# A change to a kernel

A Trainium2 kernel in Tile. Each change is traced through the code before it is run; then its result is given, and at the end why.

## The reference

~~~python
import numpy as np
import jax
import jax.numpy as jnp
def _softmax(x, axis=-1):
    return jax.nn.softmax(x, axis=axis)
def _gelu(x):
    return jax.nn.gelu(x, approximate=True)
def _silu(x):
    return jax.nn.silu(x)
def _sigmoid(x):
    return jax.nn.sigmoid(x)
def _layernorm(x, axis=-1, eps=1e-05):
    m = jnp.mean(x, axis=axis, keepdims=True)
    v = jnp.var(x, axis=axis, keepdims=True)
    return (x - m) / jnp.sqrt(v + eps)
def _scatter_add(tgt, idx, src, axis=0):
    return tgt.at[idx].add(src)
def _segment_sum(src, seg, n):
    return jax.ops.segment_sum(src, seg, n)
kernel_name = 'mk_cond_resid_d1_seqx_r4_d36b50'
def setup_inputs(seed: int=0):
    np.random.seed(seed)
    _w = jnp.asarray
    def _rec_inputs():
        import jax
        import jax.numpy as jnp
        _rk = jax.random.key(seed)
        x = -0.0005207 + 1.001 * jax.random.normal(jax.random.fold_in(_rk, 1), (8, 512, 256), jnp.float32)
        _lenS = 512 - jax.random.randint(jax.random.fold_in(_rk, 7), (8,), 0, max(1, 512 // 4) + 1, jnp.int32)
        _lenS2 = 512 - jax.random.randint(jax.random.fold_in(_rk, 8), (8,), 0, max(1, 512 // 4) + 1, jnp.int32)
        fside_Bx8_0 = jax.random.uniform(jax.random.fold_in(_rk, 11), (8, 8), jnp.float32, 0.0, 0.556406)
        condB_sharedgateprob = jax.random.uniform(jax.random.fold_in(_rk, 12), (8,), jnp.float32, 0.0, 0.794948)
        return (x, fside_Bx8_0, condB_sharedgateprob)
    x, fside_Bx8_0, condB_sharedgateprob = _rec_inputs()
    def _L0_cond_setup():
        import jax, jax.numpy as jnp
        import numpy as np
        E, B, S, D, F = (8, 2, 256, 256, 1024)
        key = jax.random.key(seed)
        ks = jax.random.split(key, 9)
        sc_d = 1.0 / np.sqrt(D)
        sc_f = 1.0 / np.sqrt(F)
        hidden_states = jax.random.normal(ks[0], (B, S, D), dtype=jnp.float32)
        gating_probs = jax.nn.softmax(jax.random.normal(ks[1], (B, E), dtype=jnp.float32), axis=-1)
        shared_gate_prob = jax.nn.sigmoid(jax.random.normal(ks[2], (B, 1), dtype=jnp.float32))
        Wg = jax.random.normal(ks[3], (E, D, F), dtype=jnp.float32) * sc_d
        Wu = jax.random.normal(ks[4], (E, D, F), dtype=jnp.float32) * sc_d
        Wd = jax.random.normal(ks[5], (E, F, D), dtype=jnp.float32) * sc_f
        Sg = jax.random.normal(ks[6], (D, F), dtype=jnp.float32) * sc_d
        Su = jax.random.normal(ks[7], (D, F), dtype=jnp.float32) * sc_d
        Sd = jax.random.normal(ks[8], (F, D), dtype=jnp.float32) * sc_f
        return {'hidden_states': hidden_states, 'gating_probs': gating_probs, 'shared_gate_prob': shared_gate_prob, 'Wg': Wg, 'Wu': Wu, 'Wd': Wd, 'Sg': Sg, 'Su': Su, 'Sd': Sd}
    _L0_cond_all = _L0_cond_setup()
    _L0_cond_in = {k: v for k, v in _L0_cond_all.items() if k in ('Wg', 'Wu', 'Wd', 'Sg', 'Su', 'Sd')}
    del _L0_cond_all
    return {'x': x, 'fside_Bx8_0': fside_Bx8_0, 'condB_sharedgateprob': condB_sharedgateprob, 'L0_cond_Wg': _L0_cond_in['Wg'], 'L0_cond_Wu': _L0_cond_in['Wu'], 'L0_cond_Wd': _L0_cond_in['Wd'], 'L0_cond_Sg': _L0_cond_in['Sg'], 'L0_cond_Su': _L0_cond_in['Su'], 'L0_cond_Sd': _L0_cond_in['Sd']}
def reference(x, fside_Bx8_0, condB_sharedgateprob, L0_cond_Wg, L0_cond_Wu, L0_cond_Wd, L0_cond_Sg, L0_cond_Su, L0_cond_Sd):
    import jax
    import jax.numpy as jnp
    def _L0_cond_ref(hidden_states, gating_probs, shared_gate_prob, Wg, Wu, Wd, Sg, Su, Sd):
        import jax, jax.numpy as jnp
        import numpy as np
        E, B, S, D, F = (8, 2, 256, 256, 1024)
        h = hidden_states
        g = jnp.einsum('bsd,edf->ebsf', h, Wg)
        u = jnp.einsum('bsd,edf->ebsf', h, Wu)
        expert_outs = jnp.einsum('ebsf,efd->ebsd', jax.nn.silu(g) * u, Wd)
        expert_output = jnp.einsum('be,ebsd->bsd', gating_probs, expert_outs)
        shared = jnp.einsum('bsf,fd->bsd', jax.nn.silu(h @ Sg) * (h @ Su), Sd)
        sg = shared_gate_prob[:, :, None]
        return (1.0 - sg) * expert_output + sg * shared
    x = x + _L0_cond_ref(x, fside_Bx8_0, condB_sharedgateprob[:, None], L0_cond_Wg, L0_cond_Wu, L0_cond_Wd, L0_cond_Sg, L0_cond_Su, L0_cond_Sd)
    return x
~~~

## The kernel

This version passes the check below.

~~~python
from contextlib import ExitStack
import concourse.bass as bass
import concourse.tile as tile
from concourse import mybir
from concourse.bass import ts
from concourse.masks import make_identity
from concourse._compat import with_exitstack
F32 = mybir.dt.float32
AF = mybir.ActivationFunctionType
ALU = mybir.AluOpType
PSUM = bass.MemoryType.PSUM
@with_exitstack
def kernel_body(
    ctx: ExitStack,
    tc: tile.TileContext,
    x: bass.AP,
    gates: bass.AP,
    shared_gate: bass.AP,
    Wg: bass.AP,
    Wu: bass.AP,
    Wd: bass.AP,
    Sg: bass.AP,
    Su: bass.AP,
    Sd: bass.AP,
    out: bass.AP,
):
    nc = tc.nc
    B, S, D = x.shape
    E, _, F = Wg.shape
    P = 128
    NT = S // P
    NE = E + 1
    NI = 4
    GRP = F // (NI * P)
    NH = B // NI
    CI = (0.0, 1.0, -1.0, 2.0)
    PAIRS = ((1, 0), (0, 2), (3, 0), (1, 2), (3, 1), (3, 2))
    STARRED = 3
    OWN = (0, 1, 2, 3)
    const = ctx.enter_context(tc.tile_pool(name="const", bufs=1))
    wpool = ctx.enter_context(tc.tile_pool(name="w", bufs=5))
    atpool = ctx.enter_context(tc.tile_pool(name="at", bufs=3))
    upool = ctx.enter_context(tc.tile_pool(name="u", bufs=3))
    xpool = ctx.enter_context(tc.tile_pool(name="xp", bufs=4))
    vpool = ctx.enter_context(tc.tile_pool(name="v", bufs=3))
    bpool = ctx.enter_context(tc.tile_pool(name="b", bufs=2))
    ppool = ctx.enter_context(tc.tile_pool(name="p", bufs=6))
    ddpool = ctx.enter_context(tc.tile_pool(name="dd", bufs=8))
    hpool = ctx.enter_context(tc.tile_pool(name="h", bufs=11))
    sumpool = ctx.enter_context(tc.tile_pool(name="sum", bufs=8))
    tpool = ctx.enter_context(tc.tile_pool(name="t", bufs=2))
    apool = ctx.enter_context(tc.tile_pool(name="ap", bufs=1))
    zpool = ctx.enter_context(tc.tile_pool(name="z", bufs=6))
    spool = ctx.enter_context(tc.tile_pool(name="s", bufs=4))
    dpool = ctx.enter_context(tc.tile_pool(name="d", bufs=2))
    iopool = ctx.enter_context(tc.tile_pool(name="io", bufs=2))
    dram = ctx.enter_context(
        tc.tile_pool(name="dram", bufs=1, space=bass.MemoryType.DRAM)
    )
    ps_g = ctx.enter_context(tc.tile_pool(name="ps_g", bufs=3, space=PSUM))
    ps_o = ctx.enter_context(tc.tile_pool(name="ps_o", bufs=1, space=PSUM))
    ident = const.tile([P, P], F32, name="ident")
    make_identity(nc, ident)
    gp = nc.gpsimd
    ve = nc.vector
    paced = [False]
    def behind_in_order(ins, name):
        tc.add_manual_dep(
            ins.ins, name,
            mybir.DependencyInfo(
                mybir.DependencyClass.NoSync, mybir.DependencyReason.DATA
            ),
        )
    def transfer(to, at):
        ins = nc.sync.dma_start(to, at)
        if paced[0]:
            traced = reversed(nc.cur_bb.bb.instructions)
            product = next(i for i in traced if i.engine == mybir.EngineType.PE)
            behind_in_order(ins, product.name)
    def weights(e):
        return (Wg[e], Wu[e], Wd[e]) if e < E else (Sg, Su, Sd)
    coef = const.tile([P, NE, B], F32, name="coef")
    gt = const.tile([P, B, E], F32, name="gt")
    sgt = const.tile([P, B], F32, name="sgt")
    def load_gates():
        nc.scalar.dma_start(
            gt.rearrange("p b e -> p (b e)"),
            gates.rearrange("b e -> (b e)").partition_broadcast(P),
        )
        nc.scalar.dma_start(sgt, shared_gate.partition_broadcast(P))
    def make_coef():
        rest = const.tile([P, B], F32, name="rest")
        gp.tensor_scalar(rest, sgt, -1.0, 1.0, ALU.mult, ALU.add)
        for e in range(E):
            gp.tensor_tensor(coef[:, e, :], gt[:, :, e], rest, ALU.mult)
        gp.tensor_copy(coef[:, E, :], sgt)
    scratch = {}
    back = {}
    xhub = {}
    xdram = {}
    turned = [False, False]
    po_next = [0]
    held = [False, False]
    def new_po(name, turns=False):
        k = po_next[0]
        if held[k]:
            k = 1 - k
        if not turns:
            po_next[0] = 1 - k
        return ps_o.tile([P, S], F32, tag=f"po{k}", name=name), k
    def turn(bank, blocks):
        for t, block in enumerate(blocks):
            nc.tensor.transpose(bank[:, ts(t, P)], block, ident)
    def load_rows(pool, tag, b):
        rows = []
        for c in range(2):
            if pool is not iopool:
                t = pool.tile([P, 2, D], F32, tag=tag, name=f"xin{b}_{c}")
            elif c == 0:
                both = pool.tile([P, NT, D], F32, tag=tag, name=f"xin{b}")
            if pool is iopool:
                t = both[:, 2 * c : 2 * c + 2]
            transfer(
                t, x[b].rearrange("(p t) d -> p t d", t=NT)[:, 2 * c : 2 * c + 2, :]
            )
            rows.append(t)
        return rows
    def squares(a, b, q):
        return a[b].rearrange("s (k q d) -> q s k d", k=2, d=32)[q]
    waiting = []
    def next_square():
        if waiting:
            transfer(*waiting.pop(0))
    def all_squares():
        while waiting:
            next_square()
    def load_turned(to, b):
        at = x[b].rearrange("(c r t) d -> r t c d", r=32, t=NT)
        for k in (1, 0):
            for q in range(4):
                waiting.append((
                    to[k][ts(q, 32)].rearrange("r (t c d) -> r t c d", t=NT, d=32),
                    at[:, :, :, ts(4 * k + q, 32)],
                ))
    def first_products(u, rows):
        xt = xhub[0, 0] = xpool.tile([P, 2, S], F32, tag="x", name="x0_0")
        banks = []
        for k in range(2):
            pt, n = new_po(f"ptx0_0_{k}")
            turned[n] = True
            banks.append(pt)
        for m in range(2):
            u.bank[0, 0, m] = new_bank(u, m, "c00")
        def half(t, c):
            return t.rearrange("d (l t h) -> d l t h", l=4, h=32)[:, :, 2 * c : 2 * c + 2]
        def bring(c, k):
            at = banks[k].rearrange("d (l t h) -> d t h l", l=4, h=32)
            for t in range(2):
                nc.tensor.transpose(at[:, 2 * c + t], rows[c][:, t, ts(k, P)], ident)
            (nc.scalar.copy if k else ve.tensor_copy)(half(xt[:, k], c), half(banks[k], c))
        def product(c, m):
            nc.tensor.matmul(
                half(u.bank[0, 0, m], c), u.raw[0][:, m, 0], half(xt[:, 0], c),
                start=c == 0, stop=True, skip_group_check=True,
            )
        bring(0, 0)
        bring(0, 1)
        product(0, 0)
        bring(1, 0)
        product(0, 1)
        bring(1, 1)
        product(1, 0)
        product(1, 1)
    def turn_x(h, rows):
        for i in range(1, NI):
            xt = xpool.tile([P, 2, S], F32, tag="x", name=f"x{h}_{i}")
            for n_, k in enumerate((1, 0)):
                pt, n = new_po(f"ptx{h}_{i}_{k}")
                at = pt.rearrange("d (l t h) -> d t h l", l=4, h=32)
                for t in range(NT):
                    nc.tensor.transpose(at[:, t], rows[i][t // 2][:, t % 2, ts(k, P)], ident)
                turned[n] = True
                if k == 1:
                    nc.scalar.copy(xt[:, 1], pt)
                else:
                    ve.scalar_tensor_tensor(
                        xt[:, 0], xt[:, 1], -CI[i], pt, ALU.mult, ALU.add
                    )
                if n_ == 1:
                    xhub[h, i] = xt
                yield
    def prepare(h):
        def tile_of(name):
            return iopool.tile([P, 2, S], F32, tag="io", name=f"{name}{h}")
        for i in range(NI):
            to = xdram[h, i] = dram.tile([P, 2, S], F32, tag=f"xd{h}_{i}", name=f"xd{h}_{i}")
            rows = [
                zpool.tile([P, S], F32, tag="z", name=f"xin{i}_{k}_{h}") for k in range(2)
            ]
            load_turned(rows, NI * h + i)
            yield
            yield
            all_squares()
            both = tile_of(f"xt{i}_")
            for k in (1, 0):
                ve.transpose(both[:, k], rows[k])
                if k == 0 and CI[i] != 0.0:
                    ve.scalar_tensor_tensor(
                        both[:, 0], both[:, 1], -CI[i], both[:, 0], ALU.mult, ALU.add
                    )
                yield
            yield
            for k in (1, 0):
                transfer(to[:, k], both[:, k])
            yield
        for p, (i, j) in enumerate(PAIRS):
            d = CI[i] - CI[j]
            to = dram.tile([P, 3, S], F32, tag=f"xs{h}_{p}", name=f"xs{h}_{p}")
            at = {}
            for n in (i, j):
                at[n] = tile_of(f"f{p}_{n}_")
                transfer(at[n], xdram[h, n])
            yield
            yield
            v, B_i, B_j = at[i][:, 0], at[i][:, 1], at[j][:, 1]
            gp.tensor_tensor(v, v, at[j][:, 0], ALU.subtract)
            yield
            for B_n in (B_j, B_i):
                if d != 1.0:
                    gp.tensor_scalar(B_n, B_n, d, 0.0, ALU.mult, ALU.add)
                gp.tensor_tensor(B_n, v, B_n, ALU.add)
                yield
            yield
            yield
            for k, made in enumerate((v, B_j, B_i)):
                transfer(to[:, k], made)
            scratch[h, p] = to
            yield
    def load_x(h, i):
        xhub[h, i] = xpool.tile([P, 2, S], F32, tag="x", name=f"x{h}_{i}")
        transfer(xhub[h, i], xdram[h, i])
    def x_difference(u, p):
        i, j = PAIRS[p]
        v = vpool.tile([P, S], F32, tag="v", name=f"v{u.name}_{p}")
        if (u.h, p) not in scratch:
            ins = ve.tensor_sub(v, xhub[u.h, i][:, 0], xhub[u.h, j][:, 0])
            if p >= 2:
                behind_in_order(ins, u.latest.ins.name)
        else:
            transfer(v, scratch[u.h, p][:, 0])
        u.V[p] = v
    def x_sums(u, p):
        i, j = PAIRS[p]
        v = u.V[p]
        b = bpool.tile([P, 2, S], F32, tag="b", name=f"b{u.name}_{p}")
        if (u.h, p) not in scratch:
            d = CI[i] - CI[j]
            B_i, B_j = xhub[u.h, i][:, 1], xhub[u.h, j][:, 1]
            if d == 1.0:
                made = [ve.tensor_add(b[:, 0], v, B_j)]
                gp.tensor_tensor(b[:, 1], v, B_i, ALU.add)
            else:
                made = [
                    ve.scalar_tensor_tensor(b[:, k], B_n, d, v, ALU.mult, ALU.add)
                    for k, B_n in enumerate((B_j, B_i))
                ]
            for ins in made if p else ():
                behind_in_order(ins, u.latest.ins.name)
            scratch[u.h, p] = dram.tile(
                [P, 3, S], F32, tag=f"xs{u.h}_{p}", name=f"xs{u.h}_{p}"
            )
            u.store.append((scratch[u.h, p], v, b))
        else:
            transfer(b, scratch[u.h, p][:, 1:3])
        u.VB[p] = b
    def store_forms(u):
        for to, v, b in u.store:
            transfer(to[:, 0], v)
            transfer(to[:, 1:3], b)
        u.store = []
    def touch_banks():
        banks = [
            pool.tile([P, S], F32, tag=tag, name=f"touch{tag}{k}")
            for pool, tag, n in ((ps_g, "g0", 3), (ps_g, "g1", 3), (ps_o, "po0", 1), (ps_o, "po1", 1))
            for k in range(n)
        ]
        zero = zpool.tile([P, 2 * S], mybir.dt.bfloat16, tag="z", name="zero")[:, :S]
        ve.memset(zero, 0.0)
        warm = const.tile([P, 1], F32, name="warm")
        nc.scalar.activation(warm, ident[:, 0:1], AF.Silu)
        for bank in banks:
            nc.tensor.matmul(bank, zero[:, 0:P], zero, start=True, stop=True)
    class Unit:
        pass
    units = []
    for h in range(NH):
        for e in range(NE):
            for g in range(GRP):
                u = Unit()
                u.n, u.h, u.e, u.g = len(units), h, e, g
                u.opens = e == 0 and g == 0
                u.closes = e == NE - 1 and g == GRP - 1
                u.name = f"{h}_{e}_{g}"
                u.raw, u.at, u.U, u.W, u.V, u.VB = {}, {}, {}, {}, {}, {}
                u.Ps, u.Ds, u.f, u.bank, u.h_ = {}, {}, {}, {}, {}
                u.sg, u.rows, u.cols, u.X, u.store = {}, {}, {}, {}, []
                u.sums = []
                u.ad, u.Ud, u.Wd, u.form = {}, {}, {}, {}
                units.append(u)
    def load_w(u, i, queue=transfer):
        if i not in u.raw:
            u.raw[i] = wpool.tile([P, 2, 2, P], F32, tag="w", name=f"w{u.name}_{i}")
        t = u.raw[i]
        known = (u.e, u.g, "at", i) in forms
        for m in range(2):
            block = weights(u.e)[m][:, ts(NI * u.g + i, P)]
            if known:
                queue(t[:, m, 0], block[0:P])
            else:
                queue(t[:, m], block.rearrange("(k p) f -> p k f", p=P))
        if known:
            queue(t[:, :, 1], forms[u.e, u.g, "at", i])
    forms = {}
    def keep_form(u, name, p, tile_):
        if u.h:
            return
        at = dram.tile(
            list(tile_.shape), F32, tag=f"f{name}{u.name}{p}", name=f"f{name}{u.name}_{p}"
        )
        forms[u.e, u.g, name, p] = at
        lag = 10 if name in ("ad", "Ud") else 4
        made.append((clock[0] + lag, at, tile_))
        made.sort(key=lambda m: m[0])
    made = []
    clock = [0]
    def store_made():
        clock[0] += 1
        while made and made[0][0] <= clock[0]:
            _, to, tile_ = made.pop(0)
            transfer(to, tile_)
    def known_form(u, name, p, tile_):
        if u.h == 0 or (u.e, u.g, name, p) not in forms:
            return False
        transfer(tile_, forms[u.e, u.g, name, p])
        return True
    def make_at(u, i):
        raw = u.raw[i]
        if CI[i] == 0.0 or u.h:
            u.at[i] = raw[:, :, 1]
            return
        t = atpool.tile([P, 2, P], F32, tag="at", name=f"at{u.name}_{i}")
        at_of(t, CI[i], raw[:, :, 0], raw[:, :, 1])
        u.at[i] = t
        keep_form(u, "at", i, t)
    def at_of(t, c, a, A):
        if c == -1.0:
            gp.tensor_tensor(t, A, a, ALU.subtract)
        else:
            gp.tensor_tensor(t, a, A, ALU.add)
            if c == 2.0:
                gp.tensor_tensor(t, t, a, ALU.add)
    def scale(U, d):
        if d != 1.0:
            gp.tensor_scalar(U, U, 1.0 / d, 0.0, ALU.mult, ALU.add)
    def w_difference(u, p):
        i, j = PAIRS[p]
        U = upool.tile([P, 2, P], F32, tag="u", name=f"u{u.name}_{p}")
        u.U[p] = U
        if not known_form(u, "U", p, U):
            gp.tensor_tensor(U, u.at[i], u.at[j], ALU.subtract)
            scale(U, CI[i] - CI[j])
            keep_form(u, "U", p, U)
    def w_sums(u, p):
        i, j = PAIRS[p]
        W = bpool.tile([P, 2, 2, P], F32, tag="wb", name=f"wb{u.name}_{p}", bufs=3)
        u.W[p] = W
        if known_form(u, "W", p, W):
            return
        gp.tensor_tensor(W[:, 0], u.U[p], u.raw[i][:, :, 0], ALU.subtract)
        gp.tensor_tensor(W[:, 1], u.raw[j][:, :, 0], u.U[p], ALU.subtract)
        keep_form(u, "W", p, W)
    def load_d(u):
        t = dpool.tile([P, NI, D], F32, tag="wd", name=f"wd{u.name}")
        r0 = NI * u.g * P
        transfer(
            t, weights(u.e)[2][r0 : r0 + NI * P].rearrange("(c p) d -> p c d", p=P)
        )
        u.raw_d = t
    def make_ad(u):
        a, A = u.raw_d[:, :, 0:P], u.raw_d[:, :, P : 2 * P]
        t = dpool.tile([P, NI - 1, P], F32, tag="ad", name=f"ad{u.name}")
        known = known_form(u, "ad", 0, t)
        for i in range(NI):
            u.ad[i] = A[:, i]
            if CI[i] != 0.0:
                u.ad[i] = t[:, i - 1]
                if not known:
                    at_of(u.ad[i], CI[i], a[:, i], A[:, i])
        if known:
            return
        keep_form(u, "ad", 0, t)
    def d_difference(u, p):
        i, j = PAIRS[p]
        lo, hi = min(i, j), max(i, j)
        made = u.form[p] = upool.tile(
            [P, 3, P], F32, tag="ud", name=f"ud{u.name}_{p}", bufs=6
        )
        u.Ud[p] = made[:, 0]
        u.Wd[p] = {lo: made[:, 1], hi: made[:, 2]}
        if known_form(u, "Ud", p, made):
            return
        gp.tensor_tensor(u.Ud[p], u.ad[i], u.ad[j], ALU.subtract)
        scale(u.Ud[p], CI[i] - CI[j])
    def d_sums(u, p):
        if u.h and (u.e, u.g, "Ud", p) in forms:
            return
        i, j = PAIRS[p]
        lo, hi = min(i, j), max(i, j)
        gp.tensor_tensor(
            u.form[p][:, 1:3],
            u.Ud[p].unsqueeze(1).to_broadcast([P, 2, P]),
            u.raw_d[:, lo : hi + 1 : hi - lo, 0:P],
            ALU.subtract,
        )
        keep_form(u, "Ud", p, u.form[p])
    def new_bank(u, m, name, spare=False):
        if spare and u.n == 0:
            turned[m] = False
            return ps_o.tile([P, S], F32, tag=f"po{m}", name=f"{name}{m}_{u.name}")
        return ps_g.tile([P, S], F32, tag=f"g{m}", name=f"{name}{m}_{u.name}")
    def finish(u, m, i, j, bank):
        if m == 0:
            s = spool.tile([P, S], F32, tag="sg", name=f"sg{i}{j}_{u.name}")
            nc.scalar.activation(s, bank, AF.Silu)
            u.sg[i, j] = s
        else:
            b = NI * u.h + j
            t = hpool.tile([P, S], F32, tag="h", name=f"h{i}{j}_{u.name}")
            u.latest = ve.scalar_tensor_tensor(
                t, u.sg[i, j], coef[:, u.e, b : b + 1], bank, ALU.mult, ALU.mult
            )
            u.h_[i, j] = t
    def P_step(u, i, m):
        if (i, i, m) not in u.bank:
            bank = u.bank[i, i, m] = new_bank(u, m, f"c{i}{i}", i == 3)
            nc.tensor.matmul(
                bank, u.raw[i][:, m, 0], xhub[u.h, i][:, 0], start=True, stop=True
            )
        bank = u.bank[i, i, m]
        if i < 3:
            t = ppool.tile([P, S], F32, tag="p", name=f"P{i}{m}_{u.name}")
            nc.scalar.copy(t, bank)
            u.Ps[i, m] = t
        for p, (k, j) in enumerate(PAIRS):
            if max(k, j) == i:
                o = u.Ps[min(k, j), m]
                t = o
                if i < 3:
                    t = zpool.tile([P, S], F32, tag="z", name=f"f{k}{j}{m}_{u.name}")
                if k == i:
                    ve.tensor_sub(t, o, bank)
                else:
                    ve.tensor_sub(t, bank, o)
                u.f[p, m] = t
    def Q_step(u, i, m):
        bank = u.bank[i, i, m]
        nc.tensor.matmul(
            bank, u.at[i][:, m], xhub[u.h, i][:, 1],
            start=False, stop=True, skip_group_check=True,
        )
        t = ddpool.tile([P, S], F32, tag="dd", name=f"D{i}{m}_{u.name}")
        u.Ds[i, m] = t
        if u.n == 0 and m == 1:
            nc.scalar.copy(t, bank)
        finish(u, m, i, i, bank)
        if u.n or m == 0:
            nc.scalar.copy(t, bank)
    def seed(u, p, ms=(0, 1)):
        i, j = PAIRS[p]
        for m in ms:
            u.bank[j, i, m] = new_bank(u, m, f"c{j}{i}")
            nc.scalar.copy(u.bank[j, i, m], u.f[p, m])
    def R1_step(u, p, m):
        i, j = PAIRS[p]
        bank = u.bank[j, i, m]
        nc.tensor.matmul(
            bank, u.U[p][:, m], u.V[p], start=False, stop=True, skip_group_check=True
        )
        other = new_bank(u, m, f"c{i}{j}")
        u.bank[i, j, m] = other
        u.latest = ve.tensor_sub(other, u.Ds[j, m], bank)
    def R_step(u, p, m, r):
        i, j = PAIRS[p] if r == 0 else PAIRS[p][::-1]
        bank = u.bank[i, j, m]
        nc.tensor.matmul(
            bank, u.W[p][:, r, m], u.VB[p][:, r],
            start=False, stop=True, skip_group_check=True,
        )
        if r == 1:
            u.latest = ve.tensor_add(bank, bank, u.Ds[j, m])
        finish(u, m, i, j, bank)
    def h_sums(u, p):
        i, j = PAIRS[p]
        if not starred(u, p):
            return
        u.X[p] = tpool.tile([P, S], F32, tag="t", name=f"X{p}_{u.name}")
        ve.tensor_sub(u.X[p], u.h_[j, i], u.h_[i, j])
        for k, l in ((i, j), (j, i)):
            for which, n in (("rows", k), ("cols", l)):
                u.sums.append((which, n, (k, l)))
    def add_sum(u):
        which, n, at = u.sums.pop(0)
        sums = getattr(u, which)
        first = n not in sums
        if first:
            sums[n] = sumpool.tile([P, S], F32, tag="sum", name=f"{which}{n}_{u.name}")
        gp.tensor_tensor(sums[n], u.h_[n, n] if first else sums[n], u.h_[at], ALU.add)
    def flush_sums(u, which, n):
        while any(w == which and k == n for w, k, _ in u.sums):
            add_sum(u)
    def starred(u, p):
        return u.n + 1 < len(units) or p < STARRED
    def closes(u, p):
        return ending(u) and starred(u, p) or u.n + 2 == len(units) and p >= STARRED
    def ending(u):
        return u.closes and u.h + 1 == NH
    kept = {}
    tied = {}
    def keep(u, acc, *keys):
        for key in keys:
            if key in acc:
                kept[key] = dram.tile(
                    [P, S], F32, tag=f"kept{key[0]}{key[1]}", name=f"kept{key[0]}{key[1]}"
                )
                transfer(kept[key], acc[key])
    def down(u, acc):
        opened = u.closes and u.h + 1 < NH
        def tile_of(key):
            acc[key] = apool.tile(
                [P, S], F32, tag=f"acc{key[0]}{key[1]}", name=f"acc{key[0]}{key[1]}_{u.h}"
            )
            return acc[key]
        def put(key, bank, s):
            if key not in acc:
                if s == 1.0:
                    nc.scalar.copy(tile_of(key), bank)
                else:
                    nc.scalar.mul(tile_of(key), bank, s)
            elif s == 1.0:
                ve.tensor_add(acc[key], bank, acc[key])
            elif s == -1.0:
                ve.tensor_sub(acc[key], acc[key], bank)
            else:
                ve.scalar_tensor_tensor(acc[key], bank, s, acc[key], ALU.mult, ALU.add)
        def seeded(key, w, b):
            po, k = new_po(f"{key[0]}{key[1]}_{u.name}")
            full = key in acc and not turned[k]
            turned[k] = False
            if full:
                nc.scalar.copy(po, acc[key])
            nc.tensor.matmul(
                po, w, b, start=not full, stop=True, skip_group_check=full
            )
            return po, full
        def carried(key, w, b):
            po, full = seeded(key, w, b)
            if full:
                nc.scalar.copy(acc[key], po)
            else:
                put(key, po, 1.0)
            return po if full else acc[key]
        def single(key, w, b):
            po, k = new_po(f"{key[0]}{key[1]}_{u.name}")
            turned[k] = False
            nc.tensor.matmul(po, w, b, start=True, stop=True)
            return po, k
        late = []
        def close_late():
            while late:
                p, i, j, d = late.pop(0)
                V = acc["V", p]
                if d == 1.0:
                    gp.tensor_tensor(acc["b", i], acc["b", i], V, ALU.add)
                    gp.tensor_tensor(acc["b", j], acc["b", j], V, ALU.subtract)
                else:
                    put(("b", i), V, 1.0)
                    put(("b", j), V, -1.0)
        def pair(p):
            i, j = PAIRS[p]
            d = CI[i] - CI[j]
            A, k = single(("r", p), u.Wd[p][i], u.h_[i, j])
            put(("B", j), A, d)
            held[k] = True
            close_late()
            yield
            args = u.Wd[p][j], u.h_[j, i]
            if p in OWN and not closes(u, p):
                carried(("S", p), *args)
            else:
                if p in OWN:
                    o, full = seeded(("S", p), *args)
                    if not full:
                        ve.tensor_add(o, o, acc["S", p])
                else:
                    o, _ = single(("s", p), *args)
                put(("B", i), o, -d)
                put(("V", p), o, -1.0)
            yield
            nc.tensor.matmul(
                A, u.Ud[p], u.X[p], start=False, stop=True, skip_group_check=True
            )
            put(("V", p), A, 1.0)
            if closes(u, p):
                late.append((p, i, j, d))
            held[k] = False
            po_next[0] = 1 - k
            if opened:
                keep(u, acc, ("V", p), ("S", p))
            yield
        if u.n == 0:
            order = (0, 1, 2, 3, 4, 5, "p0", "q0", "q1", "p1", "q2", "p2", "q3", "p3")
        elif u.n + 1 < len(units):
            order = (0, 1, 2, 3, 4, "p0", "q0", 5, "q1", "p1", "q2", "p2", "q3", "p3")
        else:
            order = (0, 1, 2, "q1", "q2", "p1", "q0", "p2", "p0", "q3", "p3")
        done = {}
        for what in order:
            if isinstance(what, int):
                yield from pair(what)
                continue
            close_late()
            i = int(what[1])
            if what[0] == "p":
                flush_sums(u, "rows", i)
                done[what] = carried(("b", i), u.raw_d[:, i, 0:P], u.rows[i])
            else:
                flush_sums(u, "cols", i)
                po, _ = single(("q", i), u.ad[i], u.cols[i])
                put(("B", i), po, 1.0)
                done[what] = po
            if opened:
                keep(u, acc, ("b" if what[0] == "p" else "B", i))
            if ending(u) and f"p{i}" in done and f"q{i}" in done:
                if CI[i] != 0.0:
                    put(("B", i), done[f"p{i}"], -CI[i])
                    tied["closing"] = nc.cur_bb.bb.instructions[-1].name
                for r in (0, 1):
                    ends[u.h, i, r] = acc["bB"[r], i]
            yield
    def load_back(h, i):
        if (h, i) not in back:
            xr = iopool.tile([P, S // 32, 2, 32], F32, tag="io", name=f"xr{h}_{i}")
            for q in range(4):
                waiting.append((xr[ts(q, 32)], squares(x, NI * h + i, q)))
            back[h, i] = xr
        return back[h, i]
    def turn_back(h, i, r):
        b = NI * h + i
        block = ends.pop((h, i, r))
        pt, n = new_po(f"pto{b}_{r}")
        turned[n] = True
        turn(pt, [block[:, ts(t, P)] for t in range(NT)])
        pt = pt.rearrange("p (t d) -> p t d", t=NT)
        for c, xr in enumerate(last_rows[i]):
            part = xr[:, :, ts(r, P)]
            ins = ve.tensor_add(part, pt[:, 2 * c : 2 * c + 2], part)
            behind_in_order(ins, tied["closing"])
    def close_rows(h):
        def pair_of(name):
            return iopool.tile([P, 2, S], F32, tag="io", name=f"{name}_{h}")
        for i in range(NI):
            y = pair_of(f"y{i}")
            for r in range(2):
                transfer(y[:, r], kept["bB"[r], i])
            yield
            for p, (k, j) in enumerate(PAIRS):
                if i not in (k, j):
                    continue
                s, d = 1.0 if i == k else -1.0, CI[k] - CI[j]
                vs = pair_of(f"vs{i}_{p}")
                transfer(vs[:, 0], kept["V", p])
                if p in OWN:
                    transfer(vs[:, 1], kept["S", p])
                yield
                yield
                if p in OWN:
                    ve.tensor_sub(vs[:, 0], vs[:, 0], vs[:, 1])
                    if i == k:
                        ve.scalar_tensor_tensor(
                            y[:, 1], vs[:, 1], -d, y[:, 1], ALU.mult, ALU.add
                        )
                    yield
                ve.scalar_tensor_tensor(y[:, 0], vs[:, 0], s, y[:, 0], ALU.mult, ALU.add)
                yield
            if CI[i] != 0.0:
                ve.scalar_tensor_tensor(
                    y[:, 1], y[:, 0], -CI[i], y[:, 1], ALU.mult, ALU.add
                )
            xr = load_back(h, i)
            yield
            yield
            all_squares()
            for r in range(2):
                t = zpool.tile([P, S], F32, tag="z", name=f"to{i}_{r}_{h}")
                ve.transpose(t, y[:, r])
                gp.tensor_tensor(
                    xr[:, :, r], t.rearrange("p (c d) -> p c d", d=32), xr[:, :, r], ALU.add
                )
                yield
            for q in range(4):
                waiting.append((squares(out, NI * h + i, q), xr[ts(q, 32)]))
            yield
            all_squares()
    last_rows = {}
    tails = {}
    def tail_banks(j, pools):
        tails[j] = [
            pool.tile([P, 2, D], F32, tag=tag, name=f"tail{j}_{c}")
            for c, (pool, tag) in enumerate(pools)
        ]
    def tail(u, i, j, first):
        for t in range(NT):
            bank = tails[j][t // 2][:, t % 2]
            nc.tensor.matmul(
                bank, u.h_[i, j][:, ts(t, P)], u.raw_d[:, i],
                start=first and t % 2 == 0, stop=True, skip_group_check=True,
            )
    def store_rows(j):
        b = NI * (NH - 1) + j
        for c, xr in enumerate(last_rows[j]):
            for t in (0, 1) if j == NI - 1 and c == 1 else (slice(0, 2),):
                if j in tails:
                    ve.tensor_add(xr[:, t], tails[j][c][:, t], xr[:, t])
                at = out[b].rearrange("(p c t) d -> p c t d", c=2, t=2)[:, c]
                transfer(at[:, t], xr[:, t])
    HUB_STEPS = [
        (what[0], int(what[1]), int(what[2]))
        for what in "Q00 Q01 P10 P11 P20 P21 Q10 Q11 Q20 Q21 P30 P31 R00 Q30 R01 Q31".split()
    ]
    FIRST_STEPS = [
        (what[0], int(what[1]), int(what[2]))
        for what in "Q00 Q01 P10 P11 P20 P21 Q10 P30 P31 Q11 Q20 Q21 R00 Q30 R01 Q31".split()
    ]
    def gate_up(u, nxt):
        def differences(p):
            if u.n:
                x_difference(u, p)
            w_difference(u, p)
        def sums(p):
            if u.n:
                x_sums(u, p)
            w_sums(u, p)
        for p, make in ((0, w_difference), (0, w_sums), (1, w_difference), (1, w_sums)):
            make(u, p)
        if u.n:
            make_at(u, 3)
        w_difference(u, 2)
        ahead = ((0, x_difference), (0, x_sums), (1, x_difference), (1, x_sums), (2, x_difference))
        if u.n:
            for p, make in ahead:
                make(u, p)
        step = 0
        for kind, i, m in HUB_STEPS if u.n else FIRST_STEPS:
            if (kind, i, m) == ("P", 3, 0) and u.n or (kind, i, m) == ("Q", 1, 0) and u.n == 0:
                seed(u, 0)
            if (kind, i, m) == ("R", 0, 0) and u.n == 0:
                seed(u, 1)
            if kind == "Q":
                Q_step(u, i, m)
            elif kind == "P":
                P_step(u, i, m)
                if u.n == 0 and m == 1 and i in (1, 3):
                    for p, make in ahead[:2] if i == 1 else ahead[2:3]:
                        make(u, p)
            else:
                R1_step(u, 0, m)
                if u.n == 0 and m == 1:
                    for p, make in ahead[3:]:
                        make(u, p)
            step += 1
            store_made()
            if step == 2 and u.n:
                make_ad(u)
            if step in (3, 5, 7, 9, 11, 13) and u.n:
                d_difference(u, (step - 3) // 2)
            if step in (4, 6, 8, 10, 12, 14) and u.n:
                d_sums(u, (step - 4) // 2)
            yield
        if u.n == 0:
            make_ad(u)
        for p in range(len(PAIRS)):
            last = p + 1 == len(PAIRS)
            if p + 3 < len(PAIRS):
                differences(p + 3)
            for k in ((0, 1, 2), (3,), (4,), (), (5,), ())[p] if u.n == 0 else ():
                d_difference(u, k)
                d_sums(u, k)
            if nxt is not None:
                if 1 <= p < 5:
                    load_w(nxt, p - 1)
                if 2 <= p < 5:
                    make_at(nxt, p - 2)
            store_forms(u)
            if p == 5 and nxt is not None:
                load_d(nxt)
            if not last and u.n:
                seed(u, p + 1)
            for m in range(2):
                if not last:
                    R1_step(u, p + 1, m)
                elif nxt is not None:
                    P_step(nxt, 0, m)
                yield
                for r in range(2):
                    R_step(u, p, m, r)
                    store_made()
                    if u.n == 0 and m == 0 and r == 1:
                        if p and not last:
                            x_sums(u, p + 1)
                        if p + 3 < len(PAIRS):
                            x_difference(u, p + 3)
                    if m == 1 and r == 1:
                        h_sums(u, p)
                        if p + 2 < len(PAIRS):
                            if u.n == 0:
                                seed(u, p + 2, (0,))
                            sums(p + 2)
                            if u.n == 0:
                                seed(u, p + 2, (1,))
                    yield
    HUB = "GGD" * 8
    BLOCK = "GGDGGDGGD"
    ORDER = HUB + BLOCK * 6
    FIRST = "TGGTGGTGG" + "G" * 16 + BLOCK * 5
    LAST = (
        HUB + BLOCK * 4 + "GDGDGDGDGDGD" + "GDGDBGBXGBBGBBGBB" + "SXXXXXSSS"
    )
    ENDS = [(1, 0), (1, 1), (2, 0), (2, 1), (0, 0), (0, 1), (3, 0), (3, 1)]
    TAILS = [
        (1, 3, ((ps_g, "g0"), (ps_g, "g1"))),
        (1, 2, ((ps_g, "g0"), (ps_g, "g0"))),
        (3, 2, None),
        (2, 1, ((ps_o, "po0"), (ps_o, "po1"))),
        (3, 1, None),
        (2, 3, None),
    ]
    STORES = [0, 2, 1, 3]
    TAKE = 22
    ends = {}
    AHEAD_AT = (8, 11, 14, 17, 20)
    CLOSE_AT = (5, 8, 11, 14, 17, 20, 23)
    HAND = {mybir.EngineType.PE, mybir.EngineType.Pool}
    by_hand, first_unit = ExitStack(), ExitStack()
    by_hand.enter_context(tc.manual_schedule(engines=HAND))
    first_unit.enter_context(
        tc.manual_schedule(engines={mybir.EngineType.Activation})
    )
    load_w(units[0], 0, nc.scalar.dma_start)
    load_gates()
    touch_banks()
    loaded = []
    for i in range(NI):
        loaded.append(load_rows(hpool, "h", i))
        if i:
            load_w(units[0], i)
    turning = turn_x(0, loaded)
    first_products(units[0], loaded[0])
    for m in range(2):
        P_step(units[0], 0, m)
    load_d(units[0])
    make_coef()
    for i in range(NI):
        make_at(units[0], i)
    behind, acc, ahead, closing = iter(()), {}, prepare(1), close_rows(0)
    for u in units:
        final = u.closes
        nxt = units[u.n + 1] if u.n + 1 < len(units) else None
        g = gate_up(u, nxt)
        nG = nD = 0
        for what in FIRST if u.n == 0 else LAST if nxt is None else ORDER:
            if what == "G":
                if nG == TAKE:
                    for _ in behind:
                        pass
                    if u.opens:
                        acc = {}
                    behind = down(u, acc)
                if final and nxt is not None and nG in (18, 21, 24, 27):
                    load_x(u.h + 1, (nG - 18) // 3)
                if nxt is None and nG == 40:
                    for i in range(NI):
                        last_rows[i] = load_rows(
                            *((zpool, "z") if i < 3 else (iopool, "io")), NI * u.h + i
                        )
                if nG > TAKE and nG % 2 == 0 or nxt is None:
                    for _ in range(2 if nxt is None else 1):
                        if u.sums:
                            add_sum(u)
                for _ in range(2 if u.n and units[u.n - 1].opens else 1):
                    if nG < TAKE and u.n and units[u.n - 1].sums:
                        add_sum(units[u.n - 1])
                next(g)
                nG += 1
                next_square()
            elif what == "T":
                for _ in range(2):
                    next(turning, None)
            elif what == "B":
                turn_back(u.h, *ENDS.pop(0))
            elif what == "X":
                i, j, pools = TAILS.pop(0)
                if pools:
                    tail_banks(j, pools)
                tail(u, i, j, bool(pools))
            elif what == "S":
                store_rows(STORES.pop(0))
            else:
                next(behind, None)
                nD += 1
                if u.n >= 2 and nD in AHEAD_AT:
                    next(ahead, None)
                if u.h and u.n % (NE * GRP) >= 2 and nD in CLOSE_AT and nxt is not None:
                    next(closing, None)
        for _ in g:
            pass
        if u.closes:
            for _ in ahead:
                pass
        if u.n + 2 == len(units):
            for _ in closing:
                pass
            all_squares()
        if u.n == 0:
            paced[0] = True
            first_unit.close()
        for _ in turning:
            pass
    by_hand.close()
_INS = [
    "x",
    "fside_Bx8_0",
    "condB_sharedgateprob",
    "L0_cond_Wg",
    "L0_cond_Wu",
    "L0_cond_Wd",
    "L0_cond_Sg",
    "L0_cond_Su",
    "L0_cond_Sd",
]
_OUTS = [((8, 512, 256), "float32")]
def kernel(**inputs):
    import numpy as _np
    import concourse.bacc as _bacc
    import concourse.tile as _tile
    from concourse import mybir as _mybir
    from concourse.bass_utils import run_bass_kernel_spmd as _run
    nc = _bacc.Bacc("TRN2", target_bir_lowering=False, num_devices=1)
    arrays, args = {}, []
    for name in _INS:
        a = _np.ascontiguousarray(inputs[name])
        arrays[f"in_{name}_dram"] = a
        args.append(nc.dram_tensor(f"in_{name}_dram", a.shape, _mybir.dt.from_np(a.dtype), kind="ExternalInput").ap())
    for i, (shape, dtype) in enumerate(_OUTS):
        dt = _mybir.dt.from_np(_np.dtype(dtype))
        args.append(nc.dram_tensor(f"out_{i}_dram", shape, dt, kind="ExternalOutput").ap())
    with _tile.TileContext(nc) as tc:
        kernel_body(tc, *args)
    r = _run(nc, [arrays], core_ids=[0])
    got = tuple(r.results[0][f"out_{i}_dram"] for i in range(len(_OUTS)))
    return got[0]
~~~

## The check

Each version is built for the chip and then run in the instruction-level simulator with its race detector on. The run must end, and the outputs must be finite and agree with the reference within bounds. A version can fail by a data race, a semaphore race, a deadlock, NaN or inf, wrong values, a read of memory that it has not written, or a refusal by the build. The simulator fills memory that was never written with NaN and refuses most reads of bytes that still belong to an earlier tile. Tile gives a tile its slot at its first write; tiles of one tag take their slots in the order in which the code first writes them, while other ready work may be reordered; a deadlock over slots is found when the kernel is built.

## Change 1, to the kernel above

~~~diff
--- before.py
+++ after.py
@@ -637,12 +637,13 @@
                 flush_sums(u, "cols", i)
                 po, _ = single(("q", i), u.ad[i], u.cols[i])
                 put(("B", i), po, 1.0)
+                tied["column"] = nc.cur_bb.bb.instructions[-1].name
                 done[what] = po
             if opened:
                 keep(u, acc, ("b" if what[0] == "p" else "B", i))
             if ending(u) and f"p{i}" in done and f"q{i}" in done:
                 if CI[i] != 0.0:
-                    put(("B", i), done[f"p{i}"], -CI[i])
+                    put(("B", i), acc["b", i], -CI[i])
                     tied["closing"] = nc.cur_bb.bb.instructions[-1].name
                 for r in (0, 1):
                     ends[u.h, i, r] = acc["bB"[r], i]
@@ -725,6 +726,17 @@
                 bank, u.h_[i, j][:, ts(t, P)], u.raw_d[:, i],
                 start=first and t % 2 == 0, stop=True, skip_group_check=True,
             )
+    def turn_squares(h, i):
+        xr = back[h, i]
+        for r in (1, 0):
+            t = zpool.tile([P, S], F32, tag="z", name=f"to{i}_{r}_{h}")
+            behind_in_order(ve.transpose(t, ends.pop((h, i, r))), tied["column"])
+            gp.tensor_tensor(
+                xr[:, :, r], t.rearrange("p (c d) -> p c d", d=32), xr[:, :, r], ALU.add
+            )
+    def store_squares(h, i):
+        for q in range(4):
+            transfer(squares(out, NI * h + i, q), back[h, i][ts(q, 32)])
     def store_rows(j):
         b = NI * (NH - 1) + j
         for c, xr in enumerate(last_rows[j]):
@@ -833,9 +845,9 @@
     ORDER = HUB + BLOCK * 6
     FIRST = "TGGTGGTGG" + "G" * 16 + BLOCK * 5
     LAST = (
-        HUB + BLOCK * 4 + "GDGDGDGDGDGD" + "GDGDBGBXGBBGBBGBB" + "SXXXXXSSS"
+        HUB + BLOCK * 4 + "GDGDGDGDGDGD" + "GDGDVBGBXGQBBGGBB" + "XXXXXSSS"
     )
-    ENDS = [(1, 0), (1, 1), (2, 0), (2, 1), (0, 0), (0, 1), (3, 0), (3, 1)]
+    ENDS = [(1, 0), (1, 1), (2, 0), (2, 1), (3, 0), (3, 1)]
     TAILS = [
         (1, 3, ((ps_g, "g0"), (ps_g, "g1"))),
         (1, 2, ((ps_g, "g0"), (ps_g, "g0"))),
@@ -844,7 +856,7 @@
         (3, 1, None),
         (2, 3, None),
     ]
-    STORES = [0, 2, 1, 3]
+    STORES = [2, 1, 3]
     TAKE = 22
     ends = {}
     AHEAD_AT = (8, 11, 14, 17, 20)
@@ -888,7 +900,8 @@
                 if final and nxt is not None and nG in (18, 21, 24, 27):
                     load_x(u.h + 1, (nG - 18) // 3)
                 if nxt is None and nG == 40:
-                    for i in range(NI):
+                    load_back(u.h, 0)
+                    for i in range(1, NI):
                         last_rows[i] = load_rows(
                             *((zpool, "z") if i < 3 else (iopool, "io")), NI * u.h + i
                         )
@@ -912,6 +925,10 @@
                 if pools:
                     tail_banks(j, pools)
                 tail(u, i, j, bool(pools))
+            elif what == "V":
+                turn_squares(u.h, 0)
+            elif what == "Q":
+                store_squares(u.h, 0)
             elif what == "S":
                 store_rows(STORES.pop(0))
             else:
~~~

### Trace

1. The diff, hunk by hunk.
- `down`: records `tied["column"]` after each q put. The closing put reads `acc["b", i]` (SBUF) instead of `done[f"p{i}"]`.
- New `turn_squares` and `store_squares`: two "z" tiles, `ve.transpose` of the `ends` blocks, a Pool add into `back[h, i]` (an "io" tile), and four stores through `squares(out, ...)`.
- `LAST`: V and Q added, two B and one S removed.
- `ENDS` loses (0,0) and (0,1). `STORES` loses 0.
- At `nG == 40`: `load_back(u.h, 0)` replaces `load_rows` for i = 0.
- Dispatch of "V" and "Q".

2. Constants. B=8, S=512, D=256, F=1024, so NT=4, GRP=2, NH=2, NE=9 and 36 units. The last unit is n=35 with h=1, so i=0 there is batch b=4.

3. Do the schedule letters still count out? `HUB` gives 16 G, four `BLOCK`s 24, the next run 6, and `GDGDVBGBXGQBBGGBB` 6: 52, which equals 16 hub yields + 6·6. B occurs 6 times against 6 `ENDS`; X 1+5 = 6 against 6 `TAILS`; S 3 against 3 `STORES`. No pop fails.

4. Does `ends[1,0,*]` exist at V? `TAKE` is 22, so the new `down` receives 9 D in blocks, 6 in the next run and 2 before V, 17 in all. Its yields are 3·3 pairs plus 8 = 17. The `p0` element comes fifteenth, with `q0` already in `done`, so `ends[1,0,0]=acc["b",0]` and `ends[1,0,1]=acc["B",0]` are set. `close_late()` ran before "q1", so `late` has been folded in. `tied["column"]` by then names the q3 put, a `ve.tensor_add` earlier on the same engine. Closed.

5. Does the changed closing put read the same value? `carried` either copies `po` into `acc[key]` and returns `po`, or adds into `acc[key]` and returns `acc[key]`. Both give the same numbers. VectorE then reads two SBUF tensors of 128 partitions from the same start, which is legal. Nothing modifies `acc["b", i]` between, since `late` is already empty.

6. Slots. "io" has two. `load_back` only queues four loads in `waiting`; `load_rows` for i=3 writes its tile at once, then `xr` is first written by `next_square` after G number 40. Closing and `prepare` were exhausted before this unit, so two live tiles fit two slots. The four loads are issued by G 43, before V. "z" has six: four hold `last_rows[1]` and `last_rows[2]`, and two are left for `to0_1_1` and `to0_0_1`. The `f` tiles of the unit were seeded by about G 28. No slot cycle appears. `last_rows[0]` is read by nobody now: `turn_back` and `store_rows` are never called with 0.

7. Ordering of the new accesses. The transposes read `acc`, the Pool add waits for the transpose and for the loads of `xr`, and the stores wait for the adds; these are all tile accesses that Tile tracks. GpSimd touches SBUF only. The stored rows are those of out[4], which no other code now writes. No race is visible.

8. Which sequence row does each column hold? First the layout that `squares` requires. `squares(x, b, q)` has shape [s, k, d] and fills `xr[ts(q,32)]`, shaped [32, 16, 2, 32], so xr[32q+r, c, k, d] holds row s = 16r + c. The 32×32 block transpose (the Trainium skill says VectorE transposes only independent 32×32 blocks) sends source column 32c + r to t[32q+r, 32c + dd]. The add is therefore right only if source column 32c + r is row 16r + c.

9. Test with h=0, where `close_rows` uses it. `first_products` and `turn_x` write through "d (l t h) -> d t h l" with l=4, h=32. `load_rows` gives row 4p+t, and p = 4h+l, so row 16h+4l+t lands in column 128l+32t+h. With c = 4l+t this is column 32c+h for row 16h+c. It agrees, so the flattening in step 8 is the right reading.

10. Test with h=1, where the change uses it. `xhub[1, i]` is loaded unchanged from `xdram[1, i]`, made in `prepare(1)`. `load_turned` uses `x[b].rearrange("(c r t) d -> r t c d", r=32, t=NT)`, so row 128c+4r+t goes to free offset 128t+32c+d on partition 32q+r. After `ve.transpose` the column is 128t+32c+r for row 128c+4r+t. With p = 32c+r, that is column 128t+p for row 4p+t.

11. Does the rest of h=1 confirm that order? `turn_back` transposes `block[:, ts(t, P)]` onto `load_rows` data, row 4p+t. `tail` takes `u.h_[i, j][:, ts(t, P)]`, and `store_rows` stores row 4p+2c+t. All use 4p+t. So `acc["b",0]` and `acc["B",0]` in the last half carry column 128t+p as row 4p+t, not the order of step 9.

12. Numbers for the new path, b=4. At r=0, c=1: source column 32 is t=0, p=32, so it holds the result of row 128. `turn_squares` adds it to `xr[..., 1]`, which is x row 1, and `store_squares` writes it to out[4] row 1. At r=1, c=0: column 1 holds row 4; it is added to row 16. At r=0, c=4: column 128 is row 1, stored as row 4. Only a few rows, such as row 0, match. No later code permutes back: `store_squares` uses the same `squares` map, which undoes only the load.

13. Size of the error. The residual x is placed correctly, but the expert result is permuted over rows of batch 4. The expert sums differ from row to row with random x and have the same order as the outputs' non-residual part, so nearly the whole batch is off by the size of that term. Every value remains finite.

14. Weighing. Counts, slots, ordering and operands close (steps 3 to 7). The row-order mismatch of steps 8 to 12 holds on every schedule: the squares layout belongs to the first half's columns, and the second half's columns are in another order. The forecast is a run that ends, with wrong values in out[4].

Verdict before the run: it gives wrong values (chance of passing: 4 in 100).

### Result

The version gave wrong values.

~~~text
output 0 (8, 512, 256): relative error 2.423e-01 (under 2e-2 is asked for); farthest at (4, 257, 170): -1.5552654266357422 for 1.8794479370117188
~~~

## Trying a fix

Step 12 of the trace already found this fault. The message's batch 4 is NI * 1 + 0; row 257 = 16·16 + 1 takes source column 48, which holds row 192. The residual tile and its stores need `load_turned`'s row order.

~~~diff
--- before.py
+++ after.py
@@ -732,10 +732,14 @@
             t = zpool.tile([P, S], F32, tag="z", name=f"to{i}_{r}_{h}")
             behind_in_order(ve.transpose(t, ends.pop((h, i, r))), tied["column"])
-            gp.tensor_tensor(
-                xr[:, :, r], t.rearrange("p (c d) -> p c d", d=32), xr[:, :, r], ALU.add
-            )
+            gp.tensor_tensor(xr[:, r], t, xr[:, r], ALU.add)
     def store_squares(h, i):
-        for q in range(4):
-            transfer(squares(out, NI * h + i, q), back[h, i][ts(q, 32)])
+        at = out[NI * h + i].rearrange("(c r t) d -> r t c d", r=32, t=NT)
+        for k in (1, 0):
+            made_k = back[h, i][:, k]
+            for q in range(4):
+                transfer(
+                    at[:, :, :, ts(4 * k + q, 32)],
+                    made_k[ts(q, 32)].rearrange("r (t c d) -> r t c d", t=NT, d=32),
+                )
     def store_rows(j):
         b = NI * (NH - 1) + j
@@ -901,5 +905,7 @@
                     load_x(u.h + 1, (nG - 18) // 3)
                 if nxt is None and nG == 40:
-                    load_back(u.h, 0)
+                    xr = iopool.tile([P, 2, S], F32, tag="io", name=f"xr{u.h}_0")
+                    back[u.h, 0] = xr
+                    load_turned((xr[:, 0], xr[:, 1]), NI * u.h)
                     for i in range(1, NI):
                         last_rows[i] = load_rows(
~~~

Transposed element [32q+r, 128t+32c+d] belongs to row 128c+4r+t, and the load, the add and the stores now all use that place. The queue holds eight loads instead of four: they leave after G 40 to G 47, counted from zero, and V follows G 47, so all are written before the add. Tile size and slots stay the same. The remaining risk is the four-dimensional access pattern as a store, so far used only as a load. Chance of passing: 88 in 100.

The patched version passed the check.

The pass confirms that giving batch 4's residual load, add and stores one row order cures the fault; its two VectorE transposes stay, at eight loads and eight stores instead of four each. It was not run on a chip. The hunks were run together, so none is proven alone. `close_rows` needs no mending: `first_products` and `turn_x` wrote its half's columns in the `squares` order.

## Why change 1 failed

Change 1 used `squares`, which puts column 32c+r at row 16r+c; only the first half's columns are in that order. A 32×32 block transpose leaves each block in its place and swaps partitions and columns only inside it, since the Trainium skill says VectorE transposes only such independent blocks. The residual and the stores must therefore use the order in which the batch was loaded. Before the change `turn_back` and `store_rows` put column 128t+p back at row 4p+t. A chip would store the same misplaced rows, by the code's arithmetic (not run).

The trace in hindsight. The forecast was right, and by the true cause. Steps 8 to 12 decided it. Recounted: 52 G, six B, six X, three S, 17 yields before V, and the rows of step 12 (128 into 1, 4 into 16, 1 into 4) all hold. Step 12's "a few rows" that match are two: solving for agreement leaves rows 0 and 511.

Step 13's size of the error was an estimate; the message gives a relative error of 2.423e-01, with the farthest element in the batch that step 12 names. Step 6 counted four queued loads, all issued by G 43. The patched version queues eight, the last at G 47 counted from zero, just before V.

Steps 4, 6 and 7 left slots, ordering and the `tied` names as closed. The patched version keeps the two "z" tiles, the "io" slots and the `tied` lines and passed the same check, which settles them for the simulator only.

To carry over. When a change sends one batch out through a different store routine, work out which row each column holds at the load and which row the new store, and any tile added before it, assumes, separately for each half that is loaded differently.
